# A change to a kernel

A Trainium2 kernel in raw Bass. Each change is traced through the code before it is run; then its result is given, and at the end why.

## The inputs

From the reference program:

~~~python
kernel_name = 'mk_flamingo_gated_d2_seqx_r4_c6ae40'
~~~

The reference program's inputs, by name, type and shape:

~~~text
x: float32 [16, 128, 512]
ctx_512: float32 [16, 128, 128]
g_xattn: float32 [2]
g_ffn: float32 [2]
L0_xattn_Wq: float32 [2048, 512]
L0_xattn_w_kc_q: float32 [16, 128, 384]
L0_xattn_w_kc_kv: float32 [16, 128, 128]
L0_xattn_W_qr: float32 [16, 384, 64]
L0_xattn_W_kr: float32 [16, 128, 64]
L0_xattn_Wo: float32 [512, 2048]
L0_ffn_Wr: float32 [512, 8]
L0_ffn_br: float32 [8]
L0_ffn_W1: float32 [512, 2048]
L0_ffn_b1: float32 [2048]
L0_ffn_W2: float32 [2048, 512]
L0_ffn_b2: float32 [512]
L0_ffn_A1: float32 [8, 16, 512]
L0_ffn_B1: float32 [8, 2048, 16]
L0_ffn_A2: float32 [8, 16, 2048]
L0_ffn_B2: float32 [8, 512, 16]
L1_xattn_Wq: float32 [512, 512]
L1_xattn_Wkv_expand: float32 [1024, 128]
L1_xattn_Wout: float32 [512, 512]
L1_ffn_U: float32 [8, 512, 64]
L1_ffn_V: float32 [8, 64, 512]
L1_ffn_W1: float32 [512, 512]
L1_ffn_b1: float32 [512]
L1_ffn_W2: float32 [512, 8]
L1_ffn_b2: float32 [8]
~~~

## The kernel

This version passes the check below. Parts that the changes do not touch are left out, as marked.

~~~python
from contextlib import ExitStack
import numpy as np
import concourse.bass as bass
from concourse import mybir
ALU = mybir.AluOpType
ACT = mybir.ActivationFunctionType
AX = mybir.AxisListType.X
F32 = mybir.dt.float32
FR = mybir.dt.float32r
BF16 = mybir.dt.bfloat16
U32 = mybir.dt.uint32
NT = 2048
D = 512
NM = 4
EPS = 1e-5
NDS = 24
class Op:
    def __init__(self, eng, fn, waits):
        self.eng, self.fn, self.waits = eng, fn, waits
        self.marked = False
        self.sem = self.val = None
class Queue:
    def __init__(self, sem):
        self.sem, self.ops, self.held = sem, [], []
    def wait(self, *ops):
        self.held += flat(ops)
    def do(self, fn, *waits):
        ws = self.held + flat(waits)
        self.held = []
        for w in ws:
            w.marked = True
        op = Op(self, fn, ws)
        self.ops.append(op)
        return op
    def number(self):
        n = 0
        for op in self.ops:
            if op.marked:
                n += 1
                op.sem, op.val = self.sem, n
# ... lines 41 to 55 left out
    def __init__(self, sems):
        super().__init__(None)
        self.sems = sems
    def do(self, fn, *waits):
        n = len(self.ops)
        back = [self.ops[n - len(self.sems)]] if n >= len(self.sems) else []
        op = super().do(fn, *waits, back)
        op.sem, op.val = self.sems[n % len(self.sems)], 16 * (n // len(self.sems) + 1)
        return op
    def number(self):
        pass
    def emit(self, eng):
        seen = {}
        for op in self.ops:
            for w in op.waits:
                if seen.get(id(w.sem), 0) < w.val:
                    eng.wait_ge(w.sem, w.val)
                    seen[id(w.sem)] = w.val
            op.fn(eng).then_inc(op.sem, 16)
def flat(ops):
    out = []
    for o in ops:
        if o is None:
            continue
        if isinstance(o, (list, tuple)):
            out += flat(o)
        else:
            out.append(o)
    return out
class Buf:
    def __init__(self, ap):
        self.ap, self.free = ap, []
class Ring:
    def __init__(self, bufs):
        self.bufs, self.n = bufs, 0
    def take(self):
        b = self.bufs[self.n % len(self.bufs)]
        self.n += 1
        return b
def build(nc, i, out):
    ctx = ExitStack()
    with ctx:
        def sem(name):
            return ctx.enter_context(nc.semaphore(name))
        def sb(name, shape, dt, st=None):
            return (st or ctx).enter_context(nc.sbuf_tensor(name, shape, dt))
        PE, DVE, AC, PL = (Queue(sem(n)) for n in ("s_pe", "s_dve", "s_act", "s_pool"))
        SP = DmaQueue([sem(f"s_dma{k}") for k in range(NDS)])
        bank = [Buf(ctx.enter_context(nc.psum_tensor(f"bank{k}", [128, 512], F32))) for k in range(8)]
        AR = sb("AR", [128, 32768], FR)
        XT0 = sb("XT0", [128, 4096], FR)
        STG = sb("STG", [128, 3456], F32)
        XR = sb("XR", [128, 5, 512], F32)
# ... lines 109 to 119 left out
        MSK = sb("MSK", [128, 2, 512], F32)
# ... lines 121 to 124 left out
        MM = sb("MM", [128, 4, 24], F32)
# ... lines 126 to 132 left out
        TM = sb("TM", [128, 4, 512], FR, st12)
        WAB = sb("WAB", [128, 2112], FR, st12)
        SEL = sb("SEL", [128, 4, 128], FR, st12)
        with ExitStack() as st1:
            PT = sb("PT", [128, 2048], FR, st1)
            Pb = sb("Pb", [128, 1024], F32, st1)
            CT = sb("CT", [128, 2048], FR, st1)
# ... lines 140 to 143 left out
            Q = sb("Q", [128, 512], F32, st1)
            K = sb("K", [128, 512], F32, st1)
            kvr = sb("kvr", [128, 4, 128], F32, st1)
        AH = sb("AH", [128, 6144], FR, st12)
        BA = sb("BA", [128, 3, 4, 128], FR, st12)
        WAh, WAl, B2h, B2l = WAB[:, 0:544], WAB[:, 544:1088], WAB[:, 1088:1600], WAB[:, 1600:2112]
        scr = [nc.dram_tensor(f"scr{k}", [NT, D], F32, kind="Internal").ap() for k in range(3)]
        xs = [i["x"], scr[0], scr[1], scr[2], out]
        stored = [[None] * 16 for _ in range(5)]
        xr = Ring([Buf(XR[:, k, :]) for k in range(5)])
        slots = [Buf(STG[:, 512 * k:512 * k + 512]) for k in range(6)]
        def load(dst, src, *waits):
            return SP.do(lambda e: e.dma_start(dst, src), *waits)
        def mm(o, w, x, start, stop, *waits):
            return PE.do(lambda e: e.matmul(o, w, x, start=start, stop=stop, skip_group_check=True), *waits)
        def mm3(o, w, x, start, stop, *waits):
            mm(o, w[1], x[0], start, False, *waits)
            mm(o, w[0], x[1], False, False)
            return mm(o, w[0], x[0], False, stop)
        def tr(o, x, *waits):
            return PE.do(lambda e: e.transpose(o, x, ident[:, :]), *waits)
        def act(o, x, func, *waits, **kw):
            return AC.do(lambda e: e.activation(o, x, func, **kw), *waits)
        def tt(q, o, a, b, op, *waits):
            return q.do(lambda e: e.tensor_tensor(out=o, in0=a, in1=b, op=op), *waits)
        def ts(q, o, a, s1, s2, op0, op1, *waits):
            if op1 is None:
                return q.do(lambda e: e.tensor_scalar(out=o, in0=a, scalar1=s1, scalar2=None, op0=op0), *waits)
            return q.do(lambda e: e.tensor_scalar(out=o, in0=a, scalar1=s1, scalar2=s2, op0=op0, op1=op1), *waits)
        def stt(q, o, a, s, b, op0, op1, *waits):
            return q.do(lambda e: e.scalar_tensor_tensor(out=o, in0=a, scalar=s, in1=b, op0=op0, op1=op1), *waits)
        def copy(q, o, x, *waits):
            if q is AC:
                return act(o, x, ACT.Copy, *waits)
            return q.do(lambda e: e.tensor_copy(o, x), *waits)
        def red(o, x, op, *waits):
            return DVE.do(lambda e: e.tensor_reduce(out=o, in_=x, axis=AX, op=op), *waits)
        def recip(o, x, *waits):
            return DVE.do(lambda e: e.reciprocal(o, x), *waits)
        def split(hq, lq, hi, lo, x, *waits):
            h = copy(hq, hi, x, *waits)
            return tt(lq, lo, x, hi.bitcast(F32), ALU.subtract, h)
        def bc(ap, n):
            return ap.unsqueeze(2).to_broadcast([128, ap.shape[1], n])
        def wsplit(slot, src, n, hi, lo, *free, hq=None, rearr=None):
            raw = slot.ap[:, 0:n]
            ld = load(raw, src, slot.free)
            rv = rearr(raw) if rearr else raw
            op = split(hq or PL, PL, hi, lo, rv, ld, free)
            slot.free = [op]
            return op
        ld_id = load(ident[:, :], i["ident"])
        ld_g = load(g4[:, :], i["g4"])
        o_mh = PL.do(lambda e: e.memset(mhalf[:, :], -0.5))
        o_tg = act(tg[:, :], g4[:, :], ACT.Tanh, ld_g)
        PE.wait(ld_id, load(idb[:, :], i["identb"]), load(mkb[:, :], i["maskb"]))
        XTs = {0: Buf(XT0)}
        def halves(t, n):
            return t[:, 0:n], t[:, n:2 * n]
        lns = {}
        def ln_pre(ph, m, tb):
            par, t = (4 * ph + m) % 2, 4 * m + tb
            b = xr.take()
            ld = load(b.ap, xs[ph][128 * t:128 * t + 128, :], b.free, stored[ph][t])
            a1 = DVE.do(lambda e: e.bn_stats(st6[:, tb, :], b.ap), ld)
            a2 = DVE.do(lambda e: e.bn_aggr(mv[:, par, tb, :], st6[:, tb, :]), a1)
            a3 = ts(DVE, ve[:, par, tb:tb + 1], mv[:, par, tb, 1:2], EPS, None, ALU.add, None, a2)
            a4 = tt(PL, rstd[:, par, tb:tb + 1], ve[:, par, tb:tb + 1], mhalf[:, 0:1], ALU.pow, a3, o_mh)
            lns[ph, m, tb] = (b, a4)
        def ln_norm(ph, m, tb):
            par = (4 * ph + m) % 2
            b, a4 = lns[ph, m, tb]
            a5 = ts(DVE, b.ap, b.ap, mv[:, par, tb, 0:1], rstd[:, par, tb:tb + 1], ALU.subtract, ALU.mult, a4)
            lns[ph, m, tb] = (b, a5)
        def ln_turn(ph, m, tb, xt, ring):
            b, a5 = lns.pop((ph, m, tb))
            k = ring.take()
            for c in range(4):
                o = tr(k.ap[:, 128 * c:128 * c + 128], b.ap[:, 128 * c:128 * c + 128], k.free if c == 0 else None, a5)
            b.free = [o]
            v = xt.ap[:, :].rearrange("p (h c t) -> p h c t", h=2, c=4)[:, :, :, 128 * tb:128 * tb + 128]
            kv_ = k.ap[:, :].rearrange("p (c t) -> p c t", c=4)
            lo = split(AC, DVE, v[:, 0], v[:, 1], kv_, o, xt.free)
            k.free = [lo]
            if tb == 3:
                xt.ready = lo
                xt.free = []
            return lo
        def xh(xt, c, sl=None):
            v = xt.ap[:, :].rearrange("p (h c t) -> p h c t", h=2, c=4)
            if sl is None:
                return v[:, 0, c, :], v[:, 1, c, :]
            return v[:, 0, c, sl], v[:, 1, c, sl]
        def last_ops():
            return [q.ops[-1] for q in (PE, DVE, AC, PL) if q.ops]
        def barrier():
            w = last_ops()
            for q in (DVE, AC, PL, SP):
                q.wait([x for x in w if x.eng is not q])
        def ar(o, n):
            return AR[:, o:o + n]
        XTs[1] = Buf(AR[:, 26624:30720])
        KVT = AR[:, 30720:31744]
        KVL = AR[:, 31744:32768]
        WKR = AR[:, 24576:26624]
        kvc = MSK[:, 0, :].rearrange("p (b d) -> p b d", b=4)
        tB = MSK[:, 1, :].rearrange("p (b d) -> p b d", b=4)
        ring4 = Ring(bank[4:8])
        for tb in range(4):
            ln_pre(0, 0, tb)
        ld_cs = load(cs[:, :, :], i["cs"])
        fr = {"kvc": [], "kvr": [], "tB": [], "KVT": [], "KVL": [], "Q": [], "K": [], "Pb": [[], []],
              "PT": [[], []], "CT": [[], []], "Msb": [], "sm": [[], []]}
        rd = {}
        def kv_rope(m):
            ld = load(kvc[:, :, :], i["ctx"][512 * m:512 * m + 512, :].rearrange("(b l) d -> l b d", b=4), fr["kvc"])
            cb = cs[:, 0, :].unsqueeze(1).to_broadcast([128, 4, 128])
            sl = cs[:, 1, 0:64].unsqueeze(1).to_broadcast([128, 4, 64])
            sr = cs[:, 1, 64:128].unsqueeze(1).to_broadcast([128, 4, 64])
            a = tt(PL, kvr[:, :, :], kvc[:, :, :], cb, ALU.mult, ld, ld_cs, fr["kvr"])
            b = tt(PL, tB[:, :, 0:64], kvc[:, :, 64:128], sl, ALU.mult, fr["tB"])
            c = tt(PL, tB[:, :, 64:128], kvc[:, :, 0:64], sr, ALU.mult)
            d = tt(PL, kvr[:, :, :], kvr[:, :, :], tB[:, :, :], ALU.add, a, b, c)
            fr["kvc"], fr["tB"] = [c], [d]
            return d
        def kv_turn(d):
            k = ring4.take()
            for b in range(4):
                o = tr(k.ap[:, 128 * b:128 * b + 128], kvr[:, b, :], k.free if b == 0 else None, d)
            hi, lo = halves(KVT, 512)
            l = split(AC, DVE, hi, lo, k.ap[:, :], o, fr["KVT"])
            k.free = [l]
            rd["KVT"] = l
            fr["kvr_pe"] = o
        def kv_split(d):
            hi, lo = halves(KVL, 512)
            l = split(PL, PL, hi, lo, kvr[:, :, :].rearrange("p b d -> p (b d)"), d, fr["KVL"])
            rd["KVL"] = l
            fr["kvr"] = [l, fr["kvr_pe"]]
        AREG = [dict(ready=None, A=(ar(3072 * p, 512), ar(3072 * p + 512, 512)),
                     G=[(ar(3072 * p + 1024 + 512 * j, 512), ar(3072 * p + 2048 + 512 * j, 512)) for j in range(2)])
# ... lines 285 to 291 left out
        def prep_load(p):
            return [
                load(sKq.ap, i["kcqT"][p], sKq.free), load(sWr.ap, i["Wqr"][p], sWr.free),
                load(sWq.ap, i["Wq0"][p], sWq.free), load(sKc.ap, i["kckv"][p], sKc.free),
                load(sWo.ap, i["WoT"][p], sWo.free)]
        def prep_a(p, lds):
            kq = sKq.ap.rearrange("p (h c k) -> p h c k", h=2, c=3)
            wr = sWr.ap.rearrange("p (h c r) -> p h c r", h=2, c=3)
            k = ring4.take()
            for h in range(2):
                for c in range(3):
                    o = mm(k.ap[:, 64 * h:64 * h + 64], kq[:, h, c, :], wr[:, h, c, :], c == 0, c == 2,
                           (k.free, lds[0], lds[1]) if h + c == 0 else None)
            sKq.free = sWr.free = [o]
            e = copy(DVE, Msb[:, :], k.ap[:, 0:128], o, fr["Msb"])
            k.free = [e]
            return e
        def prep_b(p, lds, e):
            wo = sWo.ap.rearrange("p (h n) -> p h n", h=2)
            kc = sKc.ap.rearrange("p (h d) -> p h d", h=2)
            for h in range(2):
                k = ring4.take()
                o = mm(k.ap[:, :], kc[:, h, :], wo[:, h, :], True, True, k.free, lds[3], lds[4])
                hi, lo = AREG[p]["G"][h]
# ... lines 316 to 319 left out
            wq = sWq.ap.rearrange("p (h c d) -> p h c d", h=2, c=4)
            k = ring4.take()
            first = True
            for c in range(4):
# ... lines 324 to 333 left out
        def p1_q(u):
            m, p = divmod(u, 8)
            xt = XTs[m % 2]
            hi, lo = AREG[p]["A"]
            k = ring4.take()
            for c in range(4):
                s = slice(128 * c, 128 * c + 128)
# ... lines 341 to 348 left out
        def p1_k(u):
            m, p = divmod(u, 8)
            k = ring4.take()
            s = slice(128 * p, 128 * p + 128)
            hi, lo = halves(WKR, 1024)
            o = mm3(k.ap[:, :], (hi[:, s], lo[:, s]), halves(KVT, 512), True, True, k.free, rd["KVT"], rd["WKR"])
            if p == 7:
                fr["KVT"] = [o]
            e = copy(DVE, K[:, :], k.ap[:, :], o, fr["K"])
            k.free = [e]
            rd["K"] = e
        def p1_scores(u):
            ks, ns = [ring4.take(), ring4.take()], []
            for b in range(4):
                s = slice(128 * b, 128 * b + 128)
# ... lines 364 to 368 left out
            for j in range(2):
                S = sm[:, j, :]
                mx = red(S[:, 0:4], ks[j].ap[:, :].rearrange("p (b l) -> p b l", b=4), ALU.max, o, fr["sm"][j])
                nbs.append(ts(DVE, S[:, 0:4], S[:, 0:4], -1.0, None, ALU.mult, None, mx))
            for j in range(2):
                S, k = sm[:, j, :], ks[j]
                P_ = Pb[:, 512 * j:512 * j + 512]
# ... lines 376 to 385 left out
        def p1_turn(ns):
            out_ = []
            for half in range(2):
                k = ring4.take()
                for n in range(4):
                    s = slice(512 * half + 128 * n, 512 * half + 128 * n + 128)
                    o = tr(k.ap[:, 128 * n:128 * n + 128], Pb[:, s], (k.free, ns[half]) if n == 0 else None)
                fr["Pb"][half] = [o]
                hi, lo = PT[:, 512 * half:512 * half + 512], PT[:, 1024 + 512 * half:1536 + 512 * half]
                l = split(AC, DVE, hi, lo, k.ap[:, :], o, fr["PT"][half])
                k.free = [l]
                out_.append(l)
            return out_
        def p1_pv(u, pts):
# ... lines 400 to 402 left out
            for half in range(2):
                k = ring4.take()
                for n in range(2):
                    b = 2 * half + n
# ... lines 407 to 419 left out
        def p1_wo(u, cts, half):
            m, p = divmod(u, 8)
            for b in (2 * half, 2 * half + 1):
                for j in range(2):
                    n = 2 * b + j
                    s, s2 = slice(128 * n, 128 * n + 128), slice(1024 + 128 * n, 1152 + 128 * n)
                    o = mm3(bank[b].ap[:, :], (CT[:, s], CT[:, s2]), AREG[p]["G"][j], p == 0 and j == 0, p == 7 and j == 1,
                            (bank[b].free if p == 0 else None, cts[b // 2], AREG[p]["Gready"]) if j == 0 else None)
                if b % 2 == 1:
                    fr["CT"][b // 2] = [o]
                if p == 7:
                    final(0, m, b, tg[:, 0:1], o, bank[b])
            if half:
                AREG[p]["Glast"] = o
        kept = {}
        def final_load(ph, m, ring):
            for t in range(4 * m, 4 * m + 4):
                b = ring.take()
                kept[ph, t] = b, load(b.ap, xs[ph][128 * t:128 * t + 128, :], b.free, stored[ph][t])
        def final(ph, m, tb, coef, o, acc):
            t = 4 * m + tb
            b, ld = kept.pop((ph, t))
            f = stt(DVE, b.ap, acc.ap[:, :], coef, b.ap, ALU.mult, ALU.add, ld, o, o_tg)
            acc.free = [f]
            s = SP.do(lambda e: e.dma_start(xs[ph + 1][128 * t:128 * t + 128, :], b.ap), f)
            b.free = [s]
            stored[ph + 1][t] = s
        a1b, a2b, rbc, b2b = (STG[:, 1280 + 512 * k:1792 + 512 * k] for k in range(4))
        f2 = {"TM": [], "rt": [], "sel": []}
        wab = []
        def router_load():
            used = [x.free for x in (sWq, sKq, sKc, sWo, sWr)]
            f2["a1"] = f2["a2"] = f2["rbc"] = used
            slots[0].free = slots[1].free = used
            raw = slots[2].ap
            ld = load(raw[0:24, :], i["sel"], used)
            f2["sel"] = copy(PL, SEL[0:24, :, :].rearrange("p a n -> p (a n)"), raw[0:24, :], ld)
            f2["a1"] = sBA.free = [f2["sel"]]
            for b in fslots:
                b.free = [used, f2["sel"]]
            f2["c"] = [load(brb[:, :], i["br"]), load(io8[:, :], i["iota8"]),
                       load(b1c[:, :], i["b1c"]), load(b2b, i["b2b"], used)]
            wab.append(wsplit(slots[0], i["WA"][:, 0:272], 272, WAh[:, 0:272], WAl[:, 0:272]))
            wab.append(wsplit(slots[1], i["WA"][:, 272:544], 272, WAh[:, 272:544], WAl[:, 272:544]))
            wab.append(wsplit(slots[0], i["B2T"], 512, B2h, B2l))
        def router_mm(ring):
# ... lines 466 to 474 left out
            for c in range(4):
                s = slice(136 * c, 136 * c + 128)
                o = mm3(k.ap[:, :], (WAh[:, s], WAl[:, s]), xh(xt, c), c == 0, c == 3, k.free if c == 0 else None)
            t1 = copy(AC, a1b, k.ap[:, :], o, f2["a1"])
            k.free = [t1]
            return lg, t1
        def router_turn(lg, ring):
            k = ring.take()
            for tb in range(4):
                o = PE.do(lambda e, tb=tb: e.transpose(k.ap[:, 8 * tb:8 * tb + 8], rbc[0:8, 128 * tb:128 * tb + 128],
                                                       ident[0:8, 0:8]), (k.free, lg) if tb == 0 else None)
            f2["rbc"] = [o]
            a = tt(DVE, rt[:, :, :], k.ap[:, 0:32].rearrange("p (t e) -> p t e", t=4),
                   brb[:, :].unsqueeze(1).to_broadcast([128, 4, 8]), ALU.add, o, f2["rt"], f2["c"])
            k.free = [a]
            return a
        def router(es, par):
            S = lambda k: sc[:, k, :]
            a = red(S(0), rt[:, :, :], ALU.max, es)
            a = tt(DVE, rt[:, :, :], rt[:, :, :], bc(S(0), 8), ALU.subtract, a)
            a = act(rt[:, :, :], rt[:, :, :], ACT.Exp, a)
            a = red(S(1), rt[:, :, :], ALU.add, a)
            a = recip(S(1), S(1), a)
            a = tt(DVE, rt[:, :, :], rt[:, :, :], bc(S(1), 8), ALU.mult, a)
            bs = [DVE.do(lambda e, tb=tb: e.max(m8[:, tb, :], rt[:, tb, :]), a) for tb in range(4)]
            ms = [DVE.do(lambda e, tb=tb: e.max_index(ix[:, tb, :], m8[:, tb, :], rt[:, tb, :]), bs[tb]) for tb in range(4)]
            c = copy(DVE, ixf[:, :, :], ix[:, :, :], ms)
            r1 = recip(S(2), m8[:, :, 0])
            q2 = tt(DVE, w12c[:, par, :], m8[:, :, 0], m8[:, :, 1], ALU.add)
            iob = io8[:, :].unsqueeze(1).to_broadcast([128, 4, 8])
            e1 = tt(DVE, mA, iob, bc(ixf[:, :, 0], 8), ALU.is_equal, c)
            e2 = tt(DVE, mB, iob, bc(ixf[:, :, 1], 8), ALU.is_equal)
            r = tt(DVE, S(3), S(2), m8[:, :, 1], ALU.mult, r1)
            e1 = ts(DVE, mA, mA, 2.0, None, ALU.mult, None, e1)
            e2 = ts(DVE, mB, mB, 2.0, None, ALU.mult, None, e2)
            w2 = ts(DVE, w12c[:, par, :], w12c[:, par, :], tg[:, 1:2], None, ALU.mult, None, q2, o_tg)
            w1 = ts(DVE, w1c[:, par, :], m8[:, :, 0], tg[:, 1:2], None, ALU.mult, None)
            r = tt(DVE, mR, mB, bc(S(3), 8), ALU.mult, r, e2)
            f = tt(DVE, mB, mB, mA, ALU.subtract, r, e1)
            f2["rt"] = [f]
            rd["w", par] = [w1, w2]
            return f
        def mask_turn(f, ring):
            k = ring.take()
            for tb in range(4):
                o = tr(k.ap[0:24, 128 * tb:128 * tb + 128], MM[:, tb, :], (k.free, f) if tb == 0 else None)
            f2["rt"] = f2["rt"] + [o]
            l = split(AC, DVE, TM[0:24, 2, :], TM[0:24, 3, :], k.ap[0:24, :], o, f2["TM"])
            k.free = [l]
            return l
        def masks_a(t1, l, ring):
            mt = (TM[0:24, 2, :], TM[0:24, 3, :])
            kA, kB, kS = (ring.take() for _ in range(3))
            oA = mm(kA.ap[:, :], SEL[0:24, 0, :], mt[0], True, True, kA.free, l, f2["sel"])
            oB = mm(kB.ap[:, :], SEL[0:24, 1, :], mt[0], True, True, kB.free)
            mm(kS.ap[:, :], SEL[0:24, 3, :], mt[1], True, False, kS.free)
            oS = mm(kS.ap[:, :], SEL[0:24, 3, :], mt[0], False, True)
            xA = tt(DVE, a2b, kA.ap[:, :], a1b, ALU.mult, oA, t1, f2["a2"])
            sA = split(AC, DVE, TM[:, 0, :], TM[:, 1, :], a2b, xA, f2["TM"])
            xB = tt(DVE, a1b, kB.ap[:, :], a1b, ALU.mult, oB, xA)
            kB.free = [xB]
            cS = copy(AC, rbc, kS.ap[:, :], oS, f2["rbc"])
            kS.free = [cS]
            f2["a2"] = [sA]
            rd["TA"], rd["rbc"] = sA, cS
            return kA, kB, xA, xB
        def masks_b(st):
            kA, kB, xA, xB = st
            mt = (TM[0:24, 2, :], TM[0:24, 3, :])
            mm(kB.ap[:, :], SEL[0:24, 2, :], mt[1], True, False, kB.free)
            oR = mm(kB.ap[:, :], SEL[0:24, 2, :], mt[0], False, True)
            sB = split(AC, DVE, TM[:, 2, :], TM[:, 3, :], a1b, xB, oR)
            cA = copy(AC, MSK[:, 0, :], kA.ap[:, :], xA, f2["MSK"])
            kA.free = [cA]
            cR = copy(AC, MSK[:, 1, :], kB.ap[:, :], oR)
            kB.free = [cR]
            f2["a1"] = [sB]
            rd["TB"], rd["MSK"] = sB, [cA, cR]
        FB = [(ar(2048 * f, 512), ar(2048 * f + 512, 512), ar(2048 * f + 1024, 512), ar(2048 * f + 1536, 512))
# ... lines 554 to 557 left out
        def fload(f, *free):
            for k, src in enumerate((i["W1L"][f], i["W2"][128 * f:128 * f + 128, :])):
                b = fslots.pop(0)
                fslots.append(b)
                fpend.append((f, k, b, load(b.ap, src, b.free), free))
        def fsplit(hq):
            while fpend:
                f, k, b, ld, free = fpend.pop(0)
                op = split(hq, PL, FB[f][2 * k], FB[f][2 * k + 1], b.ap, ld, free)
                b.free = [op]
                fready[f] = [fready[f], op]
        barady = {}
        bafree = []
        def ba_load(F):
            f = F % 16
            b = F % 3
            raw = sBA.ap
            ld1 = load(raw[:, 0:128], i["B1T"][:, 128 * f:128 * f + 128], sBA.free)
            ld2 = load(raw[:, 128:256], i["A2T"][128 * f:128 * f + 128, :], sBA.free)
            v = BA[:, b, :, :].rearrange("p (k h) n -> p k h n", k=2)
            r2 = raw.rearrange("p (k n) -> p k n", k=2)
            l = split(PL, PL, v[:, :, 0, :], v[:, :, 1, :], r2, ld1, ld2, bafree[b])
            sBA.free = [l]
            barady[F] = l
        lds = prep_load(0)
        d0 = kv_rope(0)
        for tb in range(4):
            ln_norm(0, 0, tb)
        for tb in range(4):
            ln_turn(0, 0, tb, XTs[0], ring4)
            if tb == 1:
                e = prep_a(0, lds)
        kv_turn(d0)
        kv_split(d0)
        wk = Buf(Pb[:, 0:1024])
        ldk = load(wk.ap, i["WkrT"])
        hi, lo = halves(WKR, 1024)
        rd["WKR"] = split(PL, PL, hi, lo, wk.ap, ldk)
        fr["Pb"] = [[rd["WKR"]], [rd["WKR"]]]
        prep_b(0, lds, e)
        NU = 32
        ns_, pts_, cts_ = {}, {}, {}
        kvd = {0: d0}
        p2ptr = [0]
        for u in range(NU + 3):
            m, p = divmod(u, 8)
            nl = None
            ph, nm = (0, m + 1) if m + 1 < NM else (1, 0)
            if u < NU and 3 <= p <= 6:
                ln_norm(ph, nm, p - 3)
            if u + 1 < 8:
                nl = prep_load(u + 1)
                ne = prep_a(u + 1, nl)
            if 1 <= u <= NU:
                ns_[u - 1] = p1_scores(u - 1)
            if u < NU:
                p1_q(u)
                p1_k(u)
            if u >= 3:
                p1_wo(u - 3, cts_.pop(u - 3), 1)
            if nl is not None:
                prep_b(u + 1, nl, ne)
            if 2 <= u <= NU + 1:
                cts_[u - 2] = p1_pv(u - 2, pts_.pop(u - 2))
                if (u - 2) % 8 == 7 and (u - 2) // 8 + 1 < NM:
                    kv_split(kvd[(u - 2) // 8 + 1])
            if u < NU and p == 7 and m + 1 < NM:
                kv_turn(kvd[m + 1])
            if u < NU and 3 <= p <= 6:
                ln_turn(ph, nm, p - 3, XTs[nm % 2], ring4)
            if u < NU and 2 <= p <= 5:
                ln_pre(ph, nm, p - 2)
            if u == 8:
                router_load()
            if u < NU and p == 6 and m + 1 < NM:
                kvd[m + 1] = kv_rope(m + 1)
            if 1 <= u <= NU:
                pts_[u - 1] = p1_turn(ns_.pop(u - 1))
            if 2 <= u <= NU + 1:
                p1_wo(u - 2, cts_[u - 2], 0)
            if u < NU and p == 7:
                final_load(0, m, xr)
            fsplit(AC if u < 32 else PL)
            if u == 31:
                f2["a1"] = f2["a1"] + fslots[0].free + fslots[1].free + fslots[2].free + fslots[3].free
                f2["a2"] = f2["a1"]
                fslots = slots[0:2]
                lg, t1 = router_mm(ring4)
            if u == 32:
                fR = router(router_turn(lg, ring4), 0)
            if u == 33:
                lM = mask_turn(fR, ring4)
                f2["MSK"] = [fr["kvc"], fr["tB"]]
                bafree[:] = [fr["Q"], fr["K"], fr["kvr"]]
                for F in range(2):
                    ba_load(F)
            if u - 3 >= 24:
                q = u - 3 - 24
                w = [AREG[q]["Glast"], AREG[q]["Alast"]]
                n = 0
                while n < len(fslots) // 2 and 2048 * (p2ptr[0] + 1) <= 3072 * (q + 1):
                    fload(p2ptr[0], w)
                    p2ptr[0] += 1
                    n += 1
        masks_b(masks_a(t1, lM, ring4))
        p1_end = PE.ops[-1]
        ringZ = Ring([bank[6], bank[7]])
        AC.wait(f2["c"])
        DVE.wait(f2["c"])
        PE.wait(f2["c"])
        xt = XTs[0]
        AHf = [[AH[:, 3072 * k + 512 * j:3072 * k + 512 * j + 512] for j in range(6)] for k in range(2)]
        ahfree = [[fr["PT"], fr["Pb"]], [fr["CT"], fr["Msb"], fr["sm"]]]
        zb = {}
        def stA0(F):
            f = F % 16
            k = ringZ.take()
            zb[F] = k
            h1, l1 = FB[f][0], FB[f][1]
            for c in range(4):
                s = slice(128 * c, 128 * c + 128)
                o = mm3(k.ap[:, :], (h1[:, s], l1[:, s]), xh(xt, c), c == 0, False,
                        (k.free, xt.ready, fready[f]) if c == 0 else None)
            if f == 15:
                xt.free = [o]
        def stA1(F):
            f, k = F % 16, zb[F]
            o = mm3(k.ap[:, :], (BA[:, F % 3, 0, :], BA[:, F % 3, 1, :]), (TM[:, 0, :], TM[:, 1, :]), False, True,
                    barady[F], rd["TA"])
            return act(a1b, k.ap[:, :], ACT.Gelu_apprx_tanh, o, f2["a1"], bias=b1c[:, f:f + 1], scale=1.0)
        def stB(F, g1):
            m, f = divmod(F, 16)
            k = zb[F]
            o = mm3(k.ap[:, :], (BA[:, F % 3, 0, :], BA[:, F % 3, 1, :]), (TM[:, 2, :], TM[:, 3, :]), False, True, g1, rd["TB"])
            if f == 15:
                f2["TM"] = [o]
            g2 = act(a2b, k.ap[:, :], ACT.Gelu_apprx_tanh, o, f2["a2"], bias=b1c[:, f:f + 1], scale=1.0)
            k.free = [g2]
            H = AHf[F % 2]
            fr_ = ahfree[F % 2]
            s1 = split(DVE, DVE, H[0], H[1], a1b, g1, fr_)
            s2 = split(DVE, DVE, H[2], H[3], a2b, g2)
            t = tt(DVE, a2b, a2b, rbc, ALU.mult, s2, rd["rbc"])
            t = tt(DVE, a2b, a2b, a1b, ALU.add, t)
            f2["a1"] = [t, s1]
            s3 = split(DVE, DVE, H[4], H[5], a2b, t)
            f2["a2"] = [s3]
            if f == 15:
                f2["rbc"] = [t]
            return s2, s3
        def stCu(F, s2):
            f, H = F % 16, AHf[F % 2]
            A2 = (BA[:, F % 3, 2, :], BA[:, F % 3, 3, :])
            st, sp_ = f == 0, f == 15
            mm3(bank[4].ap[:, :], A2, (H[0], H[1]), st, sp_, s2, bank[4].free if st else None)
            o = mm3(bank[5].ap[:, :], A2, (H[2], H[3]), st, sp_, bank[5].free if st else None)
            bafree[F % 3] = [o]
            return o
        def stCm(F, s3, tbs):
            m, f = divmod(F, 16)
            H = AHf[F % 2]
            for b in tbs:
                s = slice(128 * b, 128 * b + 128)
                o = mm3(bank[b].ap[:, :], (H[4][:, s], H[5][:, s]), (FB[f][2], FB[f][3]), f == 0, False,
                        s3 if b == 0 else None, bank[b].free if f == 0 else None)
            if tbs[-1] == 3:
                ahfree[F % 2] = [o]
                if m == NM - 1:
                    flast[f] = o
        def stC(F, s2, s3):
            stCu(F, s2)
            stCm(F, s3, range(4))
        flast = [None] * 16
        def tail_a(o):
            a = tt(DVE, MSK[:, 0, :], MSK[:, 0, :], bank[4].ap[:, :], ALU.mult, o, rd["MSK"])
            bank[4].free = [a]
            b = tt(DVE, MSK[:, 1, :], MSK[:, 1, :], bank[5].ap[:, :], ALU.mult)
            bank[5].free = [b]
            return a, b
        def tail_b(ab):
            t = tt(DVE, MSK[:, 0, :], MSK[:, 0, :], MSK[:, 1, :], ALU.add, ab)
            s = split(AC, DVE, AHf[1][0], AHf[1][1], MSK[:, 0, :], t, ahfree[1])
            f2["MSK"] = [s]
            return s
        def tail_mm(s):
            os_ = []
            for tb in range(4):
                sl = slice(128 * tb, 128 * tb + 128)
                os_.append(mm3(bank[tb].ap[:, :], (AHf[1][0][:, sl], AHf[1][1][:, sl]), (B2h, B2l), False, True, s, wab))
            ahfree[1] = [os_[-1]]
            return os_
        def tail_load(m):
            bs = []
            for tb in range(4):
                t = 4 * m + tb
                b = xr.take()
                bs.append((b, load(b.ap, xs[1][128 * t:128 * t + 128, :], b.free, stored[1][t])))
            return bs
        def tail_x(m, bs):
            return [(b, stt(DVE, b.ap, b2b, w12c[:, m % 2, tb:tb + 1], b.ap, ALU.mult, ALU.add, ld, rd["w", m % 2], f2["c"]))
                    for tb, (b, ld) in enumerate(bs)]
        def tail_out(m, os_, bs):
            for tb in range(4):
                t = 4 * m + tb
                b, e = bs[tb]
                f = stt(DVE, b.ap, bank[tb].ap[:, :], w1c[:, m % 2, tb:tb + 1], b.ap, ALU.mult, ALU.add, e, os_[tb])
                bank[tb].free = [f]
                s_ = SP.do(lambda e, t=t, b=b: e.dma_start(xs[2][128 * t:128 * t + 128, :], b.ap), f)
                b.free = [s_]
                stored[2][t] = s_
        WV = (ar(0, 512), ar(512, 512))
        G3 = []
        for g in range(4):
            o = 1024 + 2304 * g
            G3.append(dict(Q=(ar(o, 512), ar(o + 512, 512)), K=(ar(o + 1024, 128), ar(o + 1152, 128)),
                           O=(ar(o + 1280, 512), ar(o + 1792, 512)), ready=[]))
# ... lines 774 to 779 left out
        def p3_piece():
            key, src, n, dst, last = pieces.pop(0)
            op = wsplit(slots[npc[0] % 2], src, n, *dst, flast[last])
            npc[0] += 1
            if key == "WV":
                rd["WV"] = op
            elif key[1] == "O":
                G3[key[0]]["Oready"] = op
            else:
                G3[key[0]]["ready"].append(op)
        class Pick:
            def __init__(self, b):
                self.b = b
            def take(self):
                return self.b
        def ba_next(F):
            if F + 2 < NF:
                ba_load(F + 2)
        tails = []
        NF = 64
# ... lines 800 to 802 left out
        for F in range(NF):
            m, f_ = divmod(F, 16)
            nxt = (1, m + 1) if m + 1 < NM else (2, 0)
            if 10 <= f_ <= 13:
                ln_pre(*nxt, f_ - 10)
            if 11 <= f_ <= 14:
                ln_norm(*nxt, f_ - 11)
            if m == NM - 1 and f_ >= 6:
                for _ in range(2 if f_ % 2 else 1):
                    if pieces:
                        p3_piece()
            if f_ < 14:
                ss[F] = stB(F, g1s.pop(F))
                if tails:
                    mp, s, bs = tails.pop()
                    tail_out(mp, tail_mm(s), bs)
                if F + 1 not in zb:
                    stA0(F + 1)
                g1s[F + 1] = stA1(F + 1)
# ... lines 822 to 825 left out
            elif f_ == 14:
                ss[F] = stB(F, g1s.pop(F))
                stA0(F + 1)
                g1s[F + 1] = stA1(F + 1)
                ln_turn(*nxt, 0, xt, Pick(zb[F]))
                s2, s3 = ss.pop(F - 1)
                stCu(F - 1, s2)
                ba_next(F)
                ln_turn(*nxt, 1, xt, Pick(zb[F]))
                stCm(F - 1, s3, range(4))
                ln_turn(*nxt, 2, xt, Pick(zb[F]))
            else:
                bs = tail_load(m)
# ... lines 839 to 841 left out
                ba_next(F)
                ln_turn(*nxt, 3, xt, Pick(zb[F - 1]))
                stCm(F - 1, s3, range(4))
                bs = tail_x(m, bs)
                if m + 1 < NM:
                    r7 = Ring([zb[F - 1], zb[F]])
                    lg, t1 = router_mm(r7)
                    fR = router(router_turn(lg, r7), (m + 1) % 2)
                s2, s3 = ss.pop(F)
                ab = tail_a(stCu(F, s2))
                ba_next(F + 1)
                if m + 1 < NM:
                    stA0(F + 1)
                    lM = mask_turn(fR, r7)
                    st = masks_a(t1, lM, Ring([bank[4], bank[5], zb[F]]))
                    stCm(F, s3, range(4))
                    s = tail_b(ab)
                    masks_b(st)
                    stA0(F + 2)
                    g1s[F + 1] = stA1(F + 1)
                    tails.append((m, s, bs))
                else:
                    stCm(F, s3, range(4))
                    last_tail = tail_b(ab), bs
            if f_ >= 1 and F < 16:
                fsplit(AC)
            if F < 16 and f_ >= 1 and p2ptr[0] < 16:
                fload(p2ptr[0], p1_end)
                p2ptr[0] += 1
# ... lines 871 to 875 left out
        while pieces:
            p3_piece()
        ctxb = xr.take()
        ld_cx = load(ctxb.ap.rearrange("p (b d) -> p b d", b=4), i["ctx"][0:512, :].rearrange("(b l) d -> l b d", b=4), ctxb.free)
        w2s = sb("w2s", [128, 4, 8], F32)
        b14 = sb("b14", [128, 4], F32)
# ... lines 882 to 887 left out
        OT = AR[:, 28672:32768].rearrange("p (h g n) -> p h g n", h=2, g=4)
        CXT = AR[:, 26624:27648].rearrange("p (h n) -> p h n", h=2)
        XF = sb("XF", [128, 4, 512], F32, st3)
        xf = Ring([Buf(XF[:, k, :]) for k in range(4)])
        sm3 = sb("sm3", [128, 4, 8], F32, st3)
        f3 = {"Q": [last_tail[0]], "K": [last_tail[0]], "CXT": [flast[15]],}
        ring8 = Ring([bank[k] for k in (6, 7, 4, 5, 0, 1, 2, 3)])
        SC3 = float(1.0 / np.sqrt(np.float32(32)))
        def p3_ctx_load(m):
            b = xr.take()
            return b, load(b.ap.rearrange("p (b d) -> p b d", b=4),
                           i["ctx"][512 * m:512 * m + 512, :].rearrange("(b l) d -> l b d", b=4), b.free)
        def p3_ctx(m, xb, ld):
            k = ring8.take()
            for b in range(4):
                s = slice(128 * b, 128 * b + 128)
                o = tr(k.ap[:, s], xb.ap[:, s], (k.free, ld) if b == 0 else None)
            xb.free = [o]
            l = split(AC, DVE, CXT[:, 0, :], CXT[:, 1, :], k.ap[:, :], o, f3["CXT"])
            k.free = [l]
            rd["CXT"] = l
        def p3_v(m):
            es = []
            for b in range(4):
                s = slice(128 * b, 128 * b + 128)
                k = ring8.take()
                o = mm3(k.ap[:, :], (CXT[:, 0, s], CXT[:, 1, s]), WV, True, True, k.free, rd["CXT"], rd["WV"])
                e = copy(AC if b % 2 else DVE, V3[:, b, :], k.ap[:, :], o, f3["V"])
                k.free = [e]
                es.append(e)
            rd["V", m] = es
        def p3_q(u, k, cs_):
            m, g = divmod(u, 4)
            xt = XTs[m % 2]
            hi, lo = G3[g]["Q"]
            for c in cs_:
                s = slice(128 * c, 128 * c + 128)
                o = mm3(k.ap[:, :], (hi[:, s], lo[:, s]), xh(xt, c), c == 0, c == 3,
                        (k.free, xt.ready, G3[g]["ready"]) if c == 0 else None)
            return o
        def p3_qout(u, k, o):
            if u % 4 == 3:
                XTs[u // 4 % 2].free = [o]
            e = copy(AC, Q3[:, :], k.ap[:, :], o, f3["Q"])
            k.free = [e]
            rd["Q"] = e
        def p3_k(u):
            m, g = divmod(u, 4)
            k = ring8.take()
            o = mm3(k.ap[:, :], G3[g]["K"], (CXT[:, 0, :], CXT[:, 1, :]), True, True, k.free, rd["CXT"], G3[g]["ready"])
            if g == 3:
                f3["CXT"] = [o]
            e = copy(DVE, K3[:, :], k.ap[:, :], o, f3["K"])
            k.free = [e]
            rd["K"] = e
        def p3_scores(u):
            ks, ns, os_ = [ring8.take() for _ in range(4)], [], []
            kq = ring8.take() if u + 1 < 16 else None
            for half in range(2):
# ... lines 947 to 949 left out
                for b in range(4):
                    s = slice(128 * b, 128 * b + 128)
                    for j in (2 * half, 2 * half + 1):
                        o = mm(ks[j].ap[:, s], Q3[32 * j:32 * j + 32, s], K3[32 * j:32 * j + 32, s], False, True)
                os_.append(o)
                if kq:
                    oq = p3_q(u + 1, kq, (2 * half, 2 * half + 1))
            def largest(j):
                S, k = sm3[:, j, :], ks[j]
                mx = red(S[:, 0:4], k.ap[:, :].rearrange("p (h l) -> p h l", h=4), ALU.max, os_[j // 2], f3["sm"][j])
                return ts(DVE, S[:, 0:4], S[:, 0:4], -SC3, None, ALU.mult, None, mx)
            nbs = {0: largest(0), 1: largest(1)}
            for j in range(4):
                k, nb = ks[j], nbs[j]
                S = sm3[:, j, :]
                P_ = P3[:, u % 2, 512 * j:512 * j + 512]
# ... lines 966 to 969 left out
                            f3["P"][u % 2][j] if b == 0 else None, bias=S[:, b:b + 1], scale=SC3, accum_out=S[:, 4 + b:5 + b])
                k.free = [e]
                r = recip(S[:, 4:8], S[:, 4:8], e)
                n_ = tt(DVE if j % 2 else PL, P_.rearrange("p (h l) -> p h l", h=4), P_.rearrange("p (h l) -> p h l", h=4),
                        bc(S[:, 4:8], 128), ALU.mult, r)
                f3["sm"][j] = [n_]
                ns.append(n_)
            f3["Q"] = f3["K"] = [o]
            if kq:
                p3_qout(u + 1, kq, oq)
            return ns
        def p3_turn(u, ns):
            es = []
            for b in range(4):
                k = ring8.take()
                for n in range(4):
                    s = slice(512 * b + 128 * n, 512 * b + 128 * n + 128)
                    o = tr(k.ap[:, 128 * n:128 * n + 128], P3[:, u % 2, s], (k.free, ns[b]) if n == 0 else None)
                f3["P"][u % 2][b] = [o]
                e = copy(AC if b % 2 else DVE, PT3[:, 512 * b:512 * b + 512], k.ap[:, :], o, f3["PT"][b])
                k.free = [e]
                es.append(e)
            return es
        def p3_av(u, pts):
            m, g = divmod(u, 4)
            k = ring8.take()
            for b in range(4):
                for j in range(4):
                    h = 4 * g + j
                    o = mm(k.ap[32 * j:32 * j + 32, 128 * b:128 * b + 128], V3[:, b, 32 * h:32 * h + 32],
                           PT3[:, 512 * j + 128 * b:512 * j + 128 * b + 128], True, True,
                           (k.free, pts, rd["V", m]) if j + b == 0 else None)
            f3["PT"] = [[o] for _ in range(4)]
            if g == 3:
                f3["V"] = [o]
            l = split(AC, DVE, OT[:, 0, g, :], OT[:, 1, g, :], k.ap[:, :], o, f3["OT"])
            k.free = [l]
            rd["OT", g] = l
        def p3_wo(m):
            for b in range(4):
                s = slice(128 * b, 128 * b + 128)
                k = ring8.take()
                for g in range(4):
                    o = mm3(k.ap[:, :], (OT[:, 0, g, s], OT[:, 1, g, s]), G3[g]["O"], g == 0, g == 3,
                            (k.free if g == 0 else None, rd["OT", g], G3[g]["Oready"]))
                final(2, m, b, tg[:, 2:3], o, k)
            f3["OT"] = [o]
        kq = ring8.take()
        p3_qout(0, kq, p3_q(0, kq, range(4)))
        p3_ctx(0, ctxb, ld_cx)
        p3_k(0)
        tail_out(NM - 1, tail_mm(last_tail[0]), last_tail[1])
        ends = last_ops()
        f3.update({"V": ends, "OT": ends, "P": [[ends] * 4, [ends] * 4], "PT": [ends] * 4, "sm": [ends] * 4})
        XTs[1] = Buf(AR[:, 22528:26624])
        for b in [XTs[1]] + slots[2:] + xf.bufs:
            b.free = ends
        ld4 = [load(w2s[:, :, :], i["W2E"], ends), load(b14[:, :], i["b14"]), load(b24[:, :], i["b24"])]
        p3_v(0)
        w4 = []
        for kind, (hi, lo), name in (("E", E4, "W1E"), ("V", V4, "VT"), ("U", U4, "U")):
            for c in range(4):
                w4.append((kind, c, hi[:, 512 * c:512 * c + 512], lo[:, 512 * c:512 * c + 512], i[name][c]))
        r4 = {"E": [], "V": [], "U": []}
        n4 = [0]
        def w4_load():
            if w4:
                kind, c, hi, lo, src = w4.pop(0)
                r4[kind].append(wsplit(slots[n4[0] % 6], src, 512, hi, lo))
                n4[0] += 1
        ns_ = {}
        for u in range(18):
            m, g = divmod(u, 4)
            nxt = (2, m + 1, XTs[(m + 1) % 2]) if m + 1 < NM else (3, 0, XTs[0])
            tiles = ((0,), (1, 2), (3,))
            if u >= 2:
                pts = p3_turn(u - 2, ns_.pop(u - 2))
            if u < 16 and g < 3:
                for tb in tiles[g]:
                    ln_pre(nxt[0], nxt[1], tb)
            if 1 <= u <= 16:
                ns_[u - 1] = p3_scores(u - 1)
            if 0 < u < 16:
                p3_k(u)
            if u < 16 and g:
                for tb in tiles[g - 1]:
                    ln_turn(nxt[0], nxt[1], tb, nxt[2], ring8)
            if u < 16 and g == 3 and m + 1 < NM:
                p3_ctx(m + 1, *cxl)
            if u >= 2:
                p3_av(u - 2, pts)
            if u > 4 and g == 1 and m < NM:
                p3_v(m)
            if u < 16 and g == 3:
                final_load(2, m, xf)
            if u >= 2 and g == 1:
                p3_wo(m - 1)
            if u < 16 and g < 3:
                for tb in tiles[g]:
                    ln_norm(nxt[0], nxt[1], tb)
            if u < 16 and g == 2 and m + 1 < NM:
                cxl = p3_ctx_load(m + 1)
            if u >= 2:
                w4_load()
        while w4:
            w4_load()
        st3.close()
        barrier()
        st4 = ExitStack()
        H4 = sb("H4", [128, 4, 512], F32, st4)
        VX = sb("VX", [128, 2, 512], F32, st4)
        VT4 = AR[:, 0:2048].rearrange("p (b n) -> p b n", b=2)
        X4 = sb("X4", [128, 8, 512], F32, st4)
        x4ld, x4free = {}, [[] for _ in range(8)]
        al = sb("al", [128, 4, 8], F32, st4)
        s4 = sb("s4", [128, 2, 4], F32, st4)
        for q in (AC, DVE):
            q.wait(ld4)
        f4 = {"H": [], "VX": [[], []], "VT": [[], []], "al": []}
        h3 = lambda t, c: t[:, 512 * c:512 * c + 512]
        def p4_h(m):
            xt = XTs[m % 2]
            es = []
            for eb in range(4):
                k = ring8.take()
                for c in range(4):
                    s = slice(512 * eb + 128 * c, 512 * eb + 128 * c + 128)
                    o = mm3(k.ap[:, :], (E4[0][:, s], E4[1][:, s]), xh(xt, c), c == 0, c == 3,
                            (k.free, xt.ready, r4["E"][eb]) if c == 0 else None)
                e = act(H4[:, eb, :], k.ap[:, :], ACT.Relu, o, f4["H"], bias=b14[:, eb:eb + 1], scale=1.0)
                k.free = [e]
                es.append(e)
            return es
        def p4_logits(es):
            k = ring8.take()
            for tb in range(4):
                for c in range(4):
                    o = mm(k.ap[:, 8 * tb:8 * tb + 8], H4[:, c, 128 * tb:128 * tb + 128], w2s[:, c, :], c == 0, c == 3,
                           (k.free, es, ld4) if tb + c == 0 else None)
            f4["H"] = [o]
            a = tt(DVE, al[:, :, :], k.ap[:, 0:32].rearrange("p (t k) -> p t k", t=4),
                   b24[:, :].unsqueeze(1).to_broadcast([128, 4, 8]), ALU.add, o, f4["al"])
            k.free = [a]
            a = red(s4[:, 0, :], al[:, :, :], ALU.max, a)
# ... lines 1114 to 1118 left out
        def ln4_load(m):
            for tb in range(4):
                t, n = 4 * m + tb, 4 * (m % 2) + tb
                x4ld[t] = load(X4[:, n, :], xs[3][128 * t:128 * t + 128, :], x4free[n], stored[3][t])
        def ln4_pre(m, tb):
            par, t = m % 2, 4 * m + tb
            x = X4[:, 4 * (m % 2) + tb, :]
            a1 = DVE.do(lambda e: e.bn_stats(st6[:, tb, :], x), x4ld[t])
            a2 = DVE.do(lambda e: e.bn_aggr(mv[:, par, tb, :], st6[:, tb, :]), a1)
            a3 = ts(DVE, ve[:, par, tb:tb + 1], mv[:, par, tb, 1:2], EPS, None, ALU.add, None, a2)
            lns[3, m, tb] = tt(PL, rstd[:, par, tb:tb + 1], ve[:, par, tb:tb + 1], mhalf[:, 0:1], ALU.pow, a3)
        def ln4_norm(m, tb):
            par = m % 2
            b = xr.take()
            a5 = ts(DVE, b.ap, X4[:, 4 * (m % 2) + tb, :], mv[:, par, tb, 0:1], rstd[:, par, tb:tb + 1],
                    ALU.subtract, ALU.mult, lns[3, m, tb], b.free)
            lns[3, m, tb] = (b, a5)
        def p4_vx(m, tb, a):
            xt = XTs[m % 2]
# ... lines 1138 to 1149 left out
        def p4_turn(tb, e):
            k = ring8.take()
            for c in range(4):
                o = tr(k.ap[:, 128 * c:128 * c + 128], VX[:, tb % 2, 128 * c:128 * c + 128], (k.free, e) if c == 0 else None)
            f4["VX"][tb % 2] = [o]
            l = split(AC, DVE, VT4[:, tb % 2, 0:512], VT4[:, tb % 2, 512:1024], k.ap[:, :], o, f4["VT"][tb % 2])
            k.free = [l]
            return l
        def p4_out(m, tb, l):
# ... lines 1159 to 1166 left out
            k.free = [f]
            s_ = SP.do(lambda e: e.dma_start(xs[4][128 * t:128 * t + 128, :], X4[:, n, :]), f)
            x4free[n] = [s_]
            stored[4][t] = s_
        ln4_load(0)
        last = None
        for m in range(NM):
            es = p4_h(m)
            if last:
                p4_out(m - 1, 2, last[2])
                p4_out(m - 1, 3, last[3])
            a = p4_logits(es)
            more = m + 1 < NM
            if more:
                ln4_load(m + 1)
# ... lines 1182 to 1185 left out
            for tb in range(5):
                if more and tb < 4:
                    ln4_norm(m + 1, tb)
                if tb < 4:
                    vs[tb] = p4_vx(m, tb, a)
                if tb >= 1:
                    ls[tb - 1] = p4_turn(tb - 1, vs[tb - 1])
                if more and tb < 4:
                    ln_turn(3, m + 1, tb, XTs[(m + 1) % 2], ring8)
                if more and tb < 2:
                    ln4_pre(m + 1, tb + 2)
                if 2 <= tb < 4:
                    p4_out(m, tb - 2, ls[tb - 2])
            last = ls
        p4_out(NM - 1, 2, last[2])
        p4_out(NM - 1, 3, last[3])
        st4.close()
        for q in (PE, DVE, AC, PL):
# ... lines 1204 to 1206 left out
        def _(e):
            PE.emit(e)
        @block.vector
        def _(e):
            DVE.emit(e)
        @block.scalar
        def _(e):
            AC.emit(e)
        @block.gpsimd
        def _(e):
            PL.emit(e)
        @block.sync
        def _(e):
            SP.emit(e)
            for op in flat(stored):
                e.wait_ge(op.sem, op.val)
def rope_tables():
    inv = (np.float32(1.0) / np.power(np.float32(10000.0), np.arange(0, 128, 2, dtype=np.float32) / np.float32(128)))
    fr = np.arange(128, dtype=np.float32)[:, None] * inv.astype(np.float32)[None, :]
    sin = np.repeat(np.sin(fr), 2, axis=-1).astype(np.float32)
    cos = np.repeat(np.cos(fr), 2, axis=-1).astype(np.float32)
    sin[:, :64] *= -1
    return np.stack([cos, sin], axis=1)
def kernel(**inputs):
# ... lines 1231 to 1233 left out
    I = {k: np.asarray(v) for k, v in inputs.items()}
    C = np.ascontiguousarray
    def rows(v):
        return C(np.broadcast_to(v[None, :], (128, v.shape[0])))
# ... lines 1238 to 1281 left out
    for name, v in a.items():
        arrays[f"in_{name}_dram"] = v
        aps[name] = nc.dram_tensor(f"in_{name}_dram", v.shape, mybir.dt.from_np(v.dtype), kind="ExternalInput").ap()
    out = nc.dram_tensor("out_0_dram", (NT, D), F32, kind="ExternalOutput").ap()
# ... lines 1286 to 1289 left out
~~~

## The check

Each version is built for the chip and then run in the instruction-level simulator with its race detector on. The run must end, and the outputs must be finite and agree with the reference within bounds. A version can fail by a data race, a semaphore race, a deadlock, NaN or inf, wrong values, a read of memory that it has not written, or a refusal by the build. The simulator fills memory that was never written with NaN and refuses most reads of bytes that still belong to an earlier tile. The race detector takes semaphore waits and drains, with what follows from them, as order. Queue order serves between TensorE's matmuls and transposes, except in the row-tile case below; on another engine it does not order a compute instruction's write after an earlier compute instruction's read, whatever the distance. It also counts as data races, when nothing orders them, two engines on one PSUM bank and 32-partition quadrant, reads included; two matmuls from different row tiles of one tiling mode into one bank and quadrant; and two Pool instructions in which different Q7 cores both read or both write the same 16 partitions, the cores being counted from each operand's start partition. A wait on an engine's compute instruction covers its earlier compute instructions. Most reads of SBUF or PSUM bytes last written under another tensor's name are refused, padding included.

## Change 1, to the kernel above

~~~diff
--- before.py
+++ after.py
@@ -201,10 +201,15 @@
         def halves(t, n):
             return t[:, 0:n], t[:, n:2 * n]
         lns = {}
+        def ln_load(ph, m, tb):
+            t = 4 * m + tb
+            b = xr.take()
+            lns[ph, m, tb] = b, load(b.ap, xs[ph][128 * t:128 * t + 128, :], b.free, stored[ph][t])
         def ln_pre(ph, m, tb):
-            par, t = (4 * ph + m) % 2, 4 * m + tb
-            b = xr.take()
-            ld = load(b.ap, xs[ph][128 * t:128 * t + 128, :], b.free, stored[ph][t])
+            par = (4 * ph + m) % 2
+            if (ph, m, tb) not in lns:
+                ln_load(ph, m, tb)
+            b, ld = lns[ph, m, tb]
             a1 = DVE.do(lambda e: e.bn_stats(st6[:, tb, :], b.ap), ld)
             a2 = DVE.do(lambda e: e.bn_aggr(mv[:, par, tb, :], st6[:, tb, :]), a1)
             a3 = ts(DVE, ve[:, par, tb:tb + 1], mv[:, par, tb, 1:2], EPS, None, ALU.add, None, a2)
@@ -627,14 +632,20 @@
                 ln_turn(ph, nm, p - 3, XTs[nm % 2], ring4)
             if u < NU and 2 <= p <= 5:
                 ln_pre(ph, nm, p - 2)
+            if u < NU and 2 <= p <= 4:
+                ln_load(ph, nm, p - 1)
             if u == 8:
                 router_load()
             if u < NU and p == 6 and m + 1 < NM:
                 kvd[m + 1] = kv_rope(m + 1)
             if 1 <= u <= NU:
                 pts_[u - 1] = p1_turn(ns_.pop(u - 1))
+            if u == 33:
+                lM = mask_turn(fR, ring4)
             if 2 <= u <= NU + 1:
                 p1_wo(u - 2, cts_[u - 2], 0)
+            if u == 34:
+                masks_b(st)
             if u < NU and p == 7:
                 final_load(0, m, xr)
             fsplit(AC if u < 32 else PL)
@@ -646,7 +657,7 @@
             if u == 32:
                 fR = router(router_turn(lg, ring4), 0)
             if u == 33:
-                lM = mask_turn(fR, ring4)
+                st = masks_a(t1, lM, ring4)
                 f2["MSK"] = [fr["kvc"], fr["tB"]]
                 bafree[:] = [fr["Q"], fr["K"], fr["kvr"]]
                 for F in range(2):
@@ -659,7 +670,6 @@
                     fload(p2ptr[0], w)
                     p2ptr[0] += 1
                     n += 1
-        masks_b(masks_a(t1, lM, ring4))
         p1_end = PE.ops[-1]
         ringZ = Ring([bank[6], bank[7]])
         AC.wait(f2["c"])
@@ -1017,8 +1027,10 @@
         kq = ring8.take()
         p3_qout(0, kq, p3_q(0, kq, range(4)))
         p3_ctx(0, ctxb, ld_cx)
+        os_ = tail_mm(last_tail[0])
         p3_k(0)
-        tail_out(NM - 1, tail_mm(last_tail[0]), last_tail[1])
+        tail_out(NM - 1, os_, last_tail[1])
+        ln_load(2, 1, 0)
         ends = last_ops()
         f3.update({"V": ends, "OT": ends, "P": [[ends] * 4, [ends] * 4], "PT": [ends] * 4, "sm": [ends] * 4})
         XTs[1] = Buf(AR[:, 22528:26624])
@@ -1060,6 +1072,9 @@
                 p3_av(u - 2, pts)
             if u > 4 and g == 1 and m < NM:
                 p3_v(m)
+            if u < 15:
+                for tb in ((1, 2), (3,), (), (0,))[g]:
+                    ln_load(*(nxt[0:2] if g < 3 else ((2, m + 2) if m + 2 < NM else (3, 0))), tb)
             if u < 16 and g == 3:
                 final_load(2, m, xf)
             if u >= 2 and g == 1:
~~~

### Trace

1. The hunks in order.
 - `ln_load` is new. It takes an `xr` slot (5 slots) and stores `(b, ld)` in `lns`; `ln_pre` loads only when the key is absent.
 - The phase 1 loop gains `ln_load(ph, nm, p - 1)` for p 2 to 4. `mask_turn` moves before `p1_wo(u - 2, ..., 0)` at u = 33, and `masks_b(st)` goes to u = 34.
 - At u = 33, `masks_a` takes the place `mask_turn` had, before `f2["MSK"]` and `ba_load`.
 - The call after the loop is removed.
 - `tail_mm` (banks 0 to 3) now precedes `p3_k(0)`, and `ln_load(2, 1, 0)` follows `tail_out`.
 - The phase 3 loop gains `ln_load` calls selected by g.

2. Names and keys. `ln_load` stores `(b, ld)`, `ln_pre` unpacks `b, ld`, then overwrites the entry with `(b, a4)`; `ln_norm` unpacks that and `ln_turn` pops it. Can a stale key suppress a load? Each (ph, m, tb) is processed once and popped, and phase 4 writes its own keys with m of at least 1 by `ln4_pre`. The keys (3, 0, tb) come only from phase 3. No stale key is found.

3. Ring `xr`, phase 1. A load's wait is `b.free` as it stands at the call, so every earlier user must already have set it.
 - First trip: the initial LN uses slots 0 to 3, and all four are turned before the loop. At u = 2, `ln_pre` takes slot 4 for tb 0 and `ln_load` takes slot 0 for tb 1. At u = 3, `ln_pre` for tb 1 finds its key and `ln_load` takes slot 1 for tb 2. At u = 4 tb 3 gets slot 2.
 - At u = 5, `ln_pre` for tb 3 uses its stored load. The guard `2 <= p <= 4` makes the last load p - 1 = 3, so tb 4 is never formed.
 - At u = 7 `final_load` takes slots 3, 4, 0, 1. Slots 4, 0 and 1 held tb 0, 1, 2, which `ln_turn` released at u = 3, 4, 5.

4. Middle trip: u = 10 takes two slots, one more than before. Slot 2 held tb 3, turned at u = 6. Slot 3 held the kept row tile tb 0, whose `final` ran in `p1_wo(7, ..., 0)` at u = 9 and set `b.free = [s]`. At u = 11 and 12 slots 4 and 0 held kept tb 1 and tb 2. Tb 2's `final` is in `p1_wo(u - 3, ..., 1)` at u = 10, earlier. Every free list is current.
 Last trip, m = 3: the loads are `xs[1]`, t = 0 to 3. `stored[1][0..3]` were set by u = 10, long before u = 26, so the DRAM reads wait for real stores.

5. Does the split of `masks_a` and `masks_b` leave bank kA exposed? `masks_a` leaves kA without a fresh `free` until `cA` in `masks_b`. Users of `ring4` after `masks_a`:
 - the remainder of u = 33 has `ba_load` and `fload`, with no bank;
 - at u = 34 `p1_scores` (u ≤ 32), `p1_pv` and `p1_turn` (u ≤ 33 and 32), and everything under `u < NU` are off. `p1_wo(31, ..., 1)` writes `bank[2]` and `bank[3]`, outside `bank[4:8]`.
 The take order of `mask_turn` and then kA, kB, kS is also unchanged, as nothing between them takes from `ring4`. The PSUM collision rule of the Trainium skill goes by bank and quadrant. `xA` (DVE) precedes `cA` (`..., xA, f2["MSK"]`) on ScalarE, and the second kB matmul waits on `kB.free = [xB]`, so no two engines meet there.

6. Operands of the earlier `masks_a`. `lM` and `t1` exist: `t1` from u = 31, `lM` from earlier at u = 33, `fR` from u = 32. `TM` rows 0:24 are written under `TM` by `mask_turn`, and the matmul waits on `l`.
 `a2b` is STG columns 1792:2304 and `a1b` 1280:1792, which overlap slots 2 to 4. Could a later `fload` land in them? At u = 31 `fslots = slots[0:2]`, columns 0:1024, while the older slots' frees join `f2["a1"]` and `f2["a2"]`. That happens after `fsplit` has emptied `fpend` in that iteration, so those frees are the final readers. `xA` waits on `f2["a2"]`, and `xB` follows `xA` and reads the `t1` data. `rbc` is written by `cS` after `f2["rbc"] = [o]`, the PE transpose that read it.

7. `masks_b` reads `f2["MSK"]`, which is set at u = 33 after `masks_a`, so it is there at u = 34. `cA` waits for the Pool readers of `kvc` and `tB`; `cR` follows on the same queue after those waits. `sB` overwrites `TM` 2 and 3 only after `oR`, the last matmul reading `mt`. In `split` the low half waits on the high one.
 `p1_end = PE.ops[-1]`: at u = 34 `p1_wo` precedes `masks_b` and no TensorE op follows, so it is again `oR`, after the last `p1_wo`. Later `fload` waits therefore still cover the AR readers.

8. `tail_mm` before `p3_k(0)`. `ring8` has handed out banks 6 and 7; `p3_k(0)` gets bank 4, whose `free` came from `tail_a`. `tail_mm` adds with `start=False` into banks 0 to 3; the zero region of `p3_k`'s start is bank 4 only, and no matmul with start touches 0 to 3 in between. `K3` is written after `f3["K"] = [last_tail[0]]`, and `tail_mm` reads `AHf[1]` and B2, ordered by `s` and `wab`.
 `ends` now has `p3_k`'s matmul as TensorE's last op. The Trainium skill states that matmuls start and complete in program order, so waiting on it covers `tail_mm`. DVE's last is the final `tail_out`. `os_` is a fresh name here and `tail_out` receives it as an argument.

9. Ring `xr`, phase 3. Let LN of (2, 0) hold a to a+3, the tail a+4, a, a+1, a+2, and `ctxb` a+3. `ln_load(2, 1, 0)` takes a+4 after `tail_out` set `b.free = [s_]`; placed one line earlier it would see old frees.
 - u = 0: `ln_pre` finds the key; loads tb 1 and 2 use a and a+1, released by tail stores. u = 1: tb 3 uses a+2. u = 2: `p3_ctx_load` uses a+3, released by `p3_ctx(0)`.
 - u = 3: (2, 2, 0) uses a+4, turned at u = 1. u = 4: a and a+1, turned at u = 2. u = 5: a+2, turned at u = 3. u = 6: a+3, released by `p3_ctx` at u = 3.
 - u = 11: m + 2 = 4 gives (3, 0, 0); `stored[3][0]` was set in `p3_wo(0)` at u = 5. u = 12 and 13 load tb 1, 2, 3. u = 15 is excluded by `u < 15`, and at g = 2 the tuple is empty.

10. Does moving loads up the in-order SP queue make a cycle? Every `do` waits on ops already created, and every queue emits in creation order, so creation order satisfies all waits. The DMA semaphores: `back` makes op n wait for op n - 24, so one semaphore never has two DMAs in flight, and a wait for 16k cannot be met early, as the Trainium skill warns for shared semaphores. The count of loads per phase is unchanged. `emit` of the engine queues is partly left out and is not altered.

11. Weighing: no fault was found. The riskiest new access is the load at u = 10 into the slot of kept tile tb 0, closed by `b.free = [s]` in `final`; next comes kA held across u = 34, closed by the absence of `ring4` takes there. The forecast is that the version passes.

Verdict before the run: it passes the check (chance of passing: 94 in 100).

### Result

The version passed the check.

## Why change 1 passed

A near version failed with a data race:

~~~text
RaceCondition: Single-core race (core 0)
WRITE(XR) without proper synchronization with prior op WRITE(XR) that updates s_dma11 to 224, but this WRITE only waited on s_dma11 >= 208. Both are SDMA packets (numbered per (queue, engine) ring, over the whole run, in the order their producers registered them): prior is packets on HWDGE queue of SP (qSPDynamicHW) engines 0,1,2,3,4,5,6,7,8,9,10,11,12,13,14,15 (#323 on engine 0); current is packets on HWDGE queue of SP (qSPDynamicHW) engines 0,1,2,3,4,5,6,7,8,9,10,11,12,13,14,15 (#328 on engine 0): same ring (engine 0), but no packet from #323 up to (not including) #328 carries DMB or WB, and [cut]
[cut]
~~~

From that version to this one:

~~~diff
--- before.py
+++ after.py
@@ -1030,6 +1030,6 @@
         os_ = tail_mm(last_tail[0])
         p3_k(0)
+        tail_out(NM - 1, os_, last_tail[1])
         ln_load(2, 1, 0)
-        tail_out(NM - 1, os_, last_tail[1])
         ends = last_ops()
         f3.update({"V": ends, "OT": ends, "P": [[ends] * 4, [ends] * 4], "PT": [ends] * 4, "sm": [ends] * 4})
~~~

The place most easily broken is `ln_load(2, 1, 0)`. XR has five slots. The (2, 0) normalisation takes a to a+3, `tail_load` takes a+4, a, a+1, a+2, and `ctxb` takes a+3, so this load takes a+4, the slot of tail tile 0. `load` uses `b.free` as it stands at the call. Only `tail_out` replaces it, with `b.free = [s_]`. The store `s_` waits on `f`, `f` on `e`, and `e` on the tail load, so the new write follows everything done to the tile.

The near version called `ln_load` one line earlier, with the older free list. Its message fits. `16 * (n // len(self.sems) + 1)` with 24 semaphores makes s_dma11 = 224 SP operation 323. Operations 323 to 326 are then likely the four tail loads, 327 the `ctxb` load and 328 `ln_load`. The wait for 208 is the `back` wait that operation 323 itself made on operation 299; `tail_x` waits for 224 on the Vector engine, but nothing that the new load waited for covers it.

The deciding rule comes from the code (a free list is read at the call), from the message, and from the Trainium skill's DMA page: a DMA's write is not ordered after an earlier DMA's write by sharing an engine or queue, and only the full completion semaphore orders the two.

On a chip. No chip run of this version is shown, and a pass in the simulator leaves that open.

The trace in hindsight. The forecast was right. Step 9 decided it: it named slot a+4 and said that "placed one line earlier it would see old frees", which is the near version's fault. Step 11 ranked the u = 10 load as the riskiest new access, while the near version's run broke at `ln_load(2, 1, 0)`, which step 9 had already closed. Step 6 leans on the left-out definition of `fslots`, and step 8 on the left-out placement of `K3`; step 10 calls the engine queues' `emit` partly left out, while no line of it is printed (only the DMA queue's is). The pass settles these for the simulator's check: the held bank kA, the earlier `masks_a` and the reordered `tail_mm` raised no fault there.

To carry over. When a prefetch is moved earlier in a ring whose free list is read at the call, find the slot's previous holder and check that the line setting its new `free` runs before the prefetch is created; queue order between two DMAs does not order a write after an earlier write, so it does not replace that wait.
